# A change to a kernel

A Trainium2 kernel in raw Bass. Each change is traced through the code before it is run; then its result is given, and at the end why.

## The inputs

From the reference program:

~~~python
kernel_name = 'mk_conv_seq_d2_conv_nhwc256_r4_bc0e19'
~~~

The reference program's inputs, by name, type and shape:

~~~text
x: float32 [16, 56, 56, 64]
L0_conv_gamma: float32 [64]
L0_conv_beta: float32 [64]
L1_conv_n1_g: float32 [64]
L1_conv_n1_b: float32 [64]
L1_conv_n2_g: float32 [64]
L1_conv_n2_b: float32 [64]
L1_conv_w1: float32 [2, 8, 8, 8]
L1_conv_b1: float32 [2, 8, 8]
L1_conv_w2: float32 [2, 8, 8, 8]
L1_conv_b2: float32 [2, 8, 8]
L1_conv_mw1: float32 [64, 256]
L1_conv_mb1: float32 [256]
L1_conv_mw2: float32 [256, 64]
L1_conv_mb2: float32 [64]
~~~

## The kernel

This version passes the check below. Parts that the changes do not touch are left out, as marked.

~~~python
from contextlib import ExitStack
import numpy as np
import concourse.bass as bass
from concourse import mybir
F32 = mybir.dt.float32
F32R = mybir.dt.float32r
I32 = mybir.dt.int32
ALU = mybir.AluOpType
ACT = mybir.ActivationFunctionType
AX_X = mybir.AxisListType.X
B, H, W, C = 16, 56, 56, 64
N_TOK = B * H * W
NB = 8
BS = C // NB
HID = 4 * C
KF = H // 2 + 1
PAIRS = B // 2
ROWS = 2 * H
RP = 128
FREE = W * C
WP = W // 2
CH = C // 2
KR = 2 * KF
KHP = (KF + 1) // 2
SPEC = KF * KF
EPS_COV, EPS_LN, LAM = 1e-3, 1e-5, 0.01
HH = HID // 2
RSQRT_GUESS = 1597463007.0
SLICES = 7
SW = W // SLICES
S1, S2, L1, L2, INVW, FIN, B_CHUNKS = 0, 8, 16, 24, 32, 40, 48
A_CHUNKS = 14
BANK_X, BANK_M, BANK_HID = 0, 3, 4
def first(i):
    return i == 0
def last_pair(i):
    return i == PAIRS - 1
L1_DVE = (1, 3, 5, 7)
B_READERS = [("act",)] * B_CHUNKS
# ... lines 40 to 44 left out
def b_done(who, k):
    return sum(who in readers for readers in B_READERS[:k + 1])
B_ACT, B_DVE = (b_done(who, B_CHUNKS - 1) for who in ("act", "dve"))
X_BESIDE = {1: [[0], [], [1], []], 2: [[2], [], [3], []], 3: [[4], [5], [6], []]}
def x_bank(i, k):
    if i == 0:
        return 5 + k % 2
    return BANK_M if i == 1 and k % 2 == 1 else BANK_X
def before_in_bank(banks):
    last = {b: k for k, b in enumerate(banks)}
    out = []
    for k, b in enumerate(banks):
        out.append((last[b], k <= last[b] and b not in banks[:k]))
        last[b] = k
    return out
B_BANK = [(1, 2, 4, 5, 6, 7)[k % 6] if k < L2 else 1 + k % 2 for k in range(B_CHUNKS)]
FIRST_WHITEN = (0, 1, 2, 3, 4, 5, 6)
Y0_DVE = 40
WIDE = 4
ORDER = (4, 0, 1, 2, 3, 5, 6, 7)
WHITEN = (BANK_X,) * 5 + (1, 2)
B_BEFORE = before_in_bank(B_BANK)
def mlp_order(i):
    order = [("n2", 0), ("n2", 1)] if last_pair(i) else [("n2", 0)]
    for s in range(SLICES):
        order += [("hid", s, m, v) for m in range(2) for v in range(2)]
        if last_pair(i):
            order += [("out", s - 2)] * (s > 1) + [("mlp", s - 1)] * (s > 0) + [("n2", s + 2)] * (s < SLICES - 2)
        else:
            order += [("mlp", s - 1)] * (s > 0) + [("n2", s + 1)] * (s < SLICES - 1) + [("out", s - 1)] * (s > 0)
    if last_pair(i):
        return order + [("mlp", SLICES - 1), ("out", SLICES - 2), ("out", SLICES - 1)]
    return order + [("mlp", SLICES - 1), ("out", SLICES - 1)]
def mlp_bank(i, what):
    if what[0] == "hid":
        return BANK_HID + 2 * what[2] + what[3]
    if last_pair(i):
        return {"n2": BANK_X, "mlp": (BANK_M, 2)[what[1] % 2], "out": 1}[what[0]]
    return BANK_X if i == PAIRS - 2 and what == ("out", SLICES - 2) else BANK_M
class MlpChunks:
    def __init__(self, i):
        self.order = mlp_order(i)
        self.at = {what: k for k, what in enumerate(self.order)}
        self.bank = [mlp_bank(i, what) for what in self.order]
        self.before = before_in_bank(self.bank)
        self.act_done = {what: n + 1 for n, what in enumerate(what for what in self.order if what[0] != "out")}
CH_MLP = [MlpChunks(i) for i in range(PAIRS)]
C_CHUNKS = len(CH_MLP[0].order)
C_ACT, C_DVE = len(CH_MLP[0].act_done), SLICES
def out_done(s):
    return s + 1
CONST_COLS = {"ident": 128, "below": C, "minus": C, "f1": KR, "f2": KR, "invw": 112, "invh": 2 * RP,
              "mask1": 256, "mask2": 128}
PARAM_COLS = {"w1": 512, "w2": 256, "mw1": HID, "mw2": 2 * C, "beta": C, "g1": C, "b1": C, "mb2": 1,
              "fb2": 128, "gamma": 1, "g2": 1, "b2": 1, "fb1": 2, "mb1": 2, "g1c": 2, "b1c": 2}
def offsets(cols):
    at, out = 0, {}
    for name, n in cols.items():
        out[name] = (at, at + n)
        at += n
    return out, at
def build(nc, x, consts, params, out):
# ... lines 107 to 110 left out
    with ExitStack() as ctx:
        def sb(name, shape, dtype=F32):
            return ctx.enter_context(nc.sbuf_tensor(name, shape, dtype))
        def sem(name):
            return ctx.enter_context(nc.semaphore(name))
        cst = sb("cst", [128, c_n])
        prm = sb("prm", [128, p_n])
        def cc(name, rows=128):
            return cst[0:rows, c_at[name][0]:c_at[name][1]]
        def pp(name, rows=128):
            return prm[0:rows, p_at[name][0]:p_at[name][1]]
# ... lines 122 to 129 left out
        CW = 130
# ... lines 131 to 148 left out
        psum = ctx.enter_context(nc.psum_tensor("psum", [128, 8, 512], F32))
# ... lines 150 to 179 left out
        DV_IDENT = 3
        DV_GRAM = DV_IDENT + 3
        DV_ROW = DV_GRAM + 1
        DV_NEG = DV_ROW + 2
        DV_COV = DV_NEG + 2
        DV_ELIM = DV_COV + 4 * (C - 1) - 1
        DV_DIAG = DV_ELIM + 3
        DV_W = DV_DIAG + 1 + 3 * 3 + 2
        DV_WY = DV_W + 2
# ... lines 189 to 214 left out
        def quarter(q, cols):
            return slice(q * WP // 4 * cols, (q + 1) * WP // 4 * cols)
        def bc(ap2, n):
            return ap2.unsqueeze(2).broadcast_to((RP, n, C))
        def row(name, n):
            return pp(name, RP).unsqueeze(1).broadcast_to((RP, n, C))
        def half_h(k):
            return h_w[:, :, :, k * WP:(k + 1) * WP]
        def row_h(name):
            return pp(name, RP).unsqueeze(2).broadcast_to((RP, C, W))
        def layer_1_parts(k):
            part, half, b = k // 4, k // 2 % 2, k % 2
            a, z = L1_PARTS[part]
            t = bank[B_BANK[L1 + k]][:, 0:(z - a) * KF]
            return [(o_v[C * b:C * b + C, half, s, a:z, :], t[C * s:C * s + C, :].rearrange("p (k w) -> p k w", w=KF),
                     pp("fb1")[C * s:C * s + C, half:half + 1]) for s in range(2)]
        with nc.Block() as block:
# ... lines 232 to 250 left out
                def load(p):
                    src = x_v[ORDER[p]]
                    sp.dma_start(xin[:], src).then_inc(x_in, 16)
                def store(p, s):
                    sp.wait_ge(c_dve, p * C_DVE + out_done(s))
                    o = out_v[ORDER[p]]
                    for b in range(2):
                        sp.dma_start(o[H * b:H * b + H, s * SW * C:(s + 1) * SW * C],
                                     oslice[C * b:C * b + H, s % 2, :]).then_inc(stored[s % 2], 16)
# ... lines 260 to 288 left out
                def scale_and_bias(i):
                    h3 = h_nat.rearrange("p (c w) -> p c w", w=W)
                    pool.wait_ge(norm1_step, 4 * i + 4)
                    nc.gpsimd.tensor_tensor(h3, h3, row_h("g1"), ALU.mult).then_inc(h_scaled, 1)
                    pool.wait_ge(h_scaled, i)
                    nc.gpsimd.tensor_tensor(h3, h3, row_h("b1"), ALU.add).then_inc(h_ready, 1)
                def first_residual():
                    h3 = h_nat.rearrange("p (c w) -> p c w", w=W)
                    y3, r3 = (t.rearrange("p (w c) -> p w c", c=C) for t in (ybuf[:], rf[0]))
                    pool.wait_ge(norm1_step, 4)
                    nc.gpsimd.tensor_tensor(r3, y3, row("b1", W), ALU.add).then_inc(r_begun, 1)
                    pool.wait_ge(pe_b, S2)
                    nc.gpsimd.tensor_tensor(h3, h3, row_h("g1"), ALU.mult).then_inc(h0_scaled, 1)
                    pool.wait_ge(r_begun, 1)
                    pool.wait_ge(h0_scaled, 1)
                    nc.gpsimd.tensor_tensor(r4[0], r4[0], h_tok, ALU.add).then_inc(r_ready, 1)
                def residual(i):
                    pool.wait_ge(h_ready, i)
                    for k in range(2):
                        ws = slice(k * WP, (k + 1) * WP)
                        if i > 1:
                            pool.wait_ge(c_dve, (i - 2) * C_DVE + out_done(3 + 3 * k))
                        nc.gpsimd.tensor_tensor(r4[i % 2][:, ws], h_tok[:, ws], y4[:, ws], ALU.add).then_inc(r_ready, 1)
                def shrunk_sum(i):
                    for c in range(8):
                        half, k = c // 4, c % 4
                        n = L2_KH[k] * C
                        pool.wait_ge(shrunk, i * 8 + c + 1)
                        yk = y_w[:, half, 8 * k:8 * k + L2_KH[k]]
                        a, b = (m[:, c % L2_BUFS, 0:n].rearrange("p (k b j) -> p k b j", b=2, j=CH) for m in (layer2, clamped))
                        nc.gpsimd.tensor_tensor(yk, a, b, ALU.subtract).then_inc(y_ready, 1)
# ... lines 320 to 330 left out
            def _(dve):
                def rsqrt_newton(r, v, t, link):
                    link(nc.vector.tensor_scalar(r.bitcast(I32), v.bitcast(I32), -0.5, RSQRT_GUESS, ALU.mult, ALU.add))
                    for _ in range(3):
                        link(nc.vector.tensor_tensor(t, r, r, ALU.mult))
                        link(nc.vector.scalar_tensor_tensor(t, v, -0.5, t, ALU.mult, ALU.mult))
                        link(nc.vector.scalar_tensor_tensor(r, t, 1.5, r, ALU.add, ALU.mult))
                def covariance_and_factor():
                    count = [0]
                    def link(ins, wait=True):
                        ins.then_inc(s_dve, 1)
                        count[0] += 1
                        if wait:
                            dve.wait_ge(s_dve, count[0])
# ... lines 345 to 349 left out
                    def centred(t, cols_out, cols_in):
                        n = (cols_in.stop - cols_in.start) // (2 * C)
                        return nc.vector.tensor_tensor(
                            cent[t % 2][0:ROWS, cols_out].rearrange("p (w k) -> p w k", k=CW)[:, :, 1:1 + 2 * C].rearrange("p w (t c) -> p w t c", t=2),
                            xbuf[t % 4][0:ROWS, cols_in].rearrange("p (w t c) -> p w t c", t=2, c=C),
                            pilot[0:ROWS, :].unsqueeze(1).unsqueeze(1).broadcast_to((ROWS, n, 2, C)),
                            ALU.subtract)
                    def centre(t):
                        dve.wait_ge(s_x[t % 4], 16 * (t // 4) + (0 if t % 4 == 0 else 16))
                        if t >= 2:
                            dve.wait_ge(s_gram, t - 1)
                        centred(t, slice(0, WP * CW), slice(0, FREE)).then_inc(s_cent, 1)
# ... lines 362 to 424 left out
                            wy[C * v:C * v + C, C * v:C * v + C].rearrange("p (j h) -> p h j", h=2),
                            wt_ps.rearrange("p (h j) -> p h j", h=2)))
                    assert count[0] == DV_WY
                def folded_weights():
                    dve.wait_ge(s_mlp_ps, 2)
                    nc.vector.tensor_tensor(hbias[:], hb_ps, pp("mb1"), ALU.add).then_inc(s_mlp, 1)
                    nc.vector.scalar_tensor_tensor(mw1s[:], mwm_ps, -float(ROWS) / C, mw1s[:], ALU.mult, ALU.add).then_inc(s_mlp, 1)
                def masked_weights():
                    dve.wait_ge(s_cst, 16)
                    for s in range(2):
                        for h in range(2):
                            cols = slice(256 * s + 128 * h, 256 * s + 128 * h + 128)
                            nc.vector.tensor_tensor(w1s[:, cols], pp("w1")[:, cols], cc("mask1")[:, 128 * s:128 * s + 128],
                                                    ALU.mult).then_inc(s_masked, 1)
                    for h in range(2):
                        nc.vector.tensor_tensor(w2s[:, 128 * h:128 * h + 128], pp("w2")[:, 128 * h:128 * h + 128], cc("mask2"),
                                                ALU.mult).then_inc(s_masked, 1)
                LN_LINKS = (17, 15)
                def stat_w(src, ws):
                    for w in ws:
                        last = nc.vector.bn_stats(stats[:, w, :], src[:, w * C:(w + 1) * C])
                    return last
                def mean_rstd(i, ln, half=None):
                    count = [1]
                    ws = slice(0, W) if half is None else slice(WP * half, WP * half + WP)
                    def link(ins):
                        ins.then_inc(ln_step[ln], 1)
                        count[0] += 1
                        return count[0]
                    def need(n):
                        dve.wait_ge(ln_step[ln], i * LN_LINKS[ln] + n + (LN_LINKS[ln] if half == 1 else 0))
                    need(1)
                    me, ve, mo, vo = (stats[:, ws, j] for j in (1, 2, 4, 5))
                    mean, dev, var, rstd, t = (small[:, 5 * ln + j, ws] for j in range(5))
                    a = link(nc.vector.tensor_tensor(dev, me, mo, ALU.subtract))
                    link(nc.vector.scalar_tensor_tensor(var, ve, C * EPS_LN, vo, ALU.add, ALU.add))
                    if ln == 0:
                        b = link(nc.vector.tensor_tensor(mean, me, mo, ALU.add))
                    need(a)
                    a = link(nc.vector.scalar_tensor_tensor(dev, dev, 0.25, dev, ALU.mult, ALU.mult))
                    if ln == 0:
                        need(b)
                        link(nc.vector.tensor_scalar(mean, mean, 0.5, None, ALU.mult))
                    need(a)
                    need(link(nc.vector.scalar_tensor_tensor(var, var, 1.0 / C, dev, ALU.mult, ALU.add)))
                    rsqrt_newton(rstd, var, t, lambda ins: need(link(ins)))
                    assert count[0] == LN_LINKS[ln]
                def norm_count(i, n):
                    return i * 4 + n
                def half_w(t, k):
                    return t[:, k * WP * C:(k + 1) * WP * C].rearrange("p (w c) -> p w c", c=C)
                def multiply_rstd(i, k):
                    nc.vector.tensor_tensor(half_w(n2, k), half_w(rf[i % 2], k), bc(small[:, 8, k * WP:(k + 1) * WP], WP),
                                            ALU.mult).then_inc(n2_ready, 1)
                def ln1_stats(i, parts):
                    dve.wait_ge(whitened, (i + 1) * 7)
                    for q in parts:
                        last = stat_w(ybuf, range(7 * q, 7 * q + 7))
                        if q == 7:
                            last.then_inc(ln_step[0], 1)
                def ln1_subtract(i, k):
                    ws = slice(k * WP, (k + 1) * WP)
                    if i == 1 and k == 0:
                        dve.wait_ge(r_ready, 1)
                    nc.vector.tensor_tensor(h_tok[:, ws], ybuf[:].rearrange("p (w j h) -> p w j h", j=CH, h=2)[:, ws],
                                            small[:, 0, ws].unsqueeze(2).unsqueeze(2).broadcast_to((RP, WP, CH, 2)),
                                            ALU.subtract).then_inc(norm1_step, 1)
                def ln1_rstd(i, k):
                    dve.wait_ge(norm1_step, norm_count(i, 2 * k + 1))
                    nc.vector.tensor_tensor(half_h(k), half_h(k),
                                            small[:, 3, k * WP:(k + 1) * WP].unsqueeze(1).unsqueeze(1).broadcast_to((RP, CH, 2, WP)),
                                            ALU.mult).then_inc(norm1_step, 1)
                def ln2(i):
                    mean_rstd(i, 1)
                    if i < PAIRS - 2:
                        ev_whiten(i + 2, [0])
                    for k in range(2):
                        multiply_rstd(i, k)
                def ev_whiten(i, ks):
                    if i == 1:
                        dve.wait_ge(r_begun, 1)
                    else:
                        dve.wait_ge(r_ready, 2 * i - 1)
                    for k in ks:
                        dve.wait_ge(pe_a, i * A_CHUNKS + 7 + k + 1)
                        nc.vector.tensor_tensor(
                            ybuf[:, k * 512:(k + 1) * 512].rearrange("p (w c) -> p w c", c=C),
                            bank[WHITEN[k]].rearrange("p (w c) -> p w c", c=C),
                            row("beta", 8), ALU.add).then_inc(whitened, 1)
                def ev_layer_1(i):
                    for k in L1_DVE:
                        dve.wait_ge(pe_b, i * B_CHUNKS + L1 + k + 1)
                        for dst, src, bias in layer_1_parts(k):
                            last = nc.vector.tensor_scalar(dst, src, bias, 0.0, ALU.add, ALU.max)
                        last.then_inc(b_dve, 1)
                def ev_layer_2(i, cs):
                    for c in cs:
                        half, k = c // 4, c % 4
                        dve.wait_ge(pe_b, i * B_CHUNKS + L2 + c + 1)
                        if c >= L2_BUFS or i > 0:
                            dve.wait_ge(y_ready, i * 8 + c - L2_BUFS + 1)
                        n = L2_KH[k] * C
                        nc.vector.tensor_tensor(
                            layer2[:, c % L2_BUFS, 0:n].rearrange("p (k m) -> p k m", m=C),
                            bank[B_BANK[L2 + c]][:, 0:n].rearrange("p (k m) -> p k m", m=C),
                            pp("fb2")[:, C * half:C * half + C].unsqueeze(1).broadcast_to((128, n // C, C)),
                            ALU.add).then_inc(b_dve, 1)
                        dve.wait_ge(b_dve, i * B_DVE + b_done("dve", L2 + c))
                        nc.vector.tensor_scalar(clamped[:, c % L2_BUFS, 0:n], layer2[:, c % L2_BUFS, 0:n], LAM, -LAM,
                                                ALU.min, ALU.max).then_inc(shrunk, 1)
                def ev_mlp(i, s):
                    k = CH_MLP[i].at["out", s]
                    dve.wait_ge(pe_c, i * C_CHUNKS + k + 1)
                    uses = 4 if s % 2 == 0 else 3
                    if s >= 2 or i > 0:
                        dve.wait_ge(stored[s % 2], 32 * (i * uses + s // 2))
                    nc.vector.tensor_tensor(
                        oslice[:, s % 2, :].rearrange("p (w h j) -> p w h j", h=2, j=CH),
                        bank[CH_MLP[i].bank[k]].rearrange("p (w h j) -> p w h j", h=2, j=CH),
                        rf[i % 2][:, s * SW * C:(s + 1) * SW * C].rearrange("p (w j h) -> p w h j", h=2, j=CH),
                        ALU.add).then_inc(c_dve, 1)
                def ev_inv_h(i, ks):
                    for k in ks:
                        if k == 0:
                            dve.wait_ge(r_ready, 2 * i + 1)
                        dve.wait_ge(pe_b, i * B_CHUNKS + FIN + k + 1)
                        q, h, c2 = k // 4, k // 2 % 2, k % 2
                        r = rf[i % 2].rearrange("p (w d j h) -> p w d j h", j=CH // 2, d=2, h=2)[:, q * WP:(q + 1) * WP, c2, :, h]
                        nc.vector.tensor_tensor(r, bank[B_BANK[FIN + k]][:, 0:7 * C].rearrange("p (w j) -> p w j", w=WP),
                                                r, ALU.add).then_inc(b_dve, 1)
                def ln2_stats(i, k):
                    dve.wait_ge(b_dve, i * B_DVE + b_done("dve", FIN + 4 * (k // 4) + 3))
                    last = stat_w(rf[i % 2], range(7 * k, 7 * k + 7))
                    if k == 7 or k == 3 and last_pair(i):
                        last.then_inc(ln_step[1], 1)
                def step(i, ahead, behind):
                    def slice_(s, e0, e1, e2, e3):
                        e0()
                        e1()
                        e2()
                        if behind and s > 0:
                            ev_mlp(i - 1, s - 1)
                        e3()
                    def next_(what, *args):
                        if ahead:
                            what(i + 1, *args)
                    if behind:
                        ln2_stats(i - 1, 4)
                        if i > 1:
                            ev_mlp(i - 2, SLICES - 1)
                        for k in range(5, 8):
                            ln2_stats(i - 1, k)
                        ln2(i - 1)
                    next_(ev_whiten, [1] if behind else [0, 1])
                    ev_layer_1(i)
                    if i == 0:
                        folded_weights()
                    slice_(0, lambda: next_(ev_whiten, [2, 3, 4]), lambda: next_(ev_whiten, [5]),
                           lambda: next_(ev_whiten, [6]), lambda: next_(ln1_stats, [0]))
                    slice_(1, lambda: ev_layer_2(i, [0]), lambda: (ev_layer_2(i, [1]), next_(ln1_stats, [1])),
                           lambda: ev_layer_2(i, [2]), lambda: (ev_layer_2(i, [3]), next_(ln1_stats, [2])))
                    slice_(2, lambda: (ev_layer_2(i, [4]), next_(ln1_stats, [3])),
                           lambda: (ev_layer_2(i, [5]), next_(ln1_stats, [4])),
                           lambda: ev_layer_2(i, [6]), lambda: (ev_layer_2(i, [7]), next_(ln1_stats, [5])))
                    slice_(3, lambda: next_(ln1_stats, [6, 7]), lambda: next_(mean_rstd, 0),
                           lambda: next_(ln1_subtract, 0), lambda: None)
                    slice_(4, lambda: next_(ln1_rstd, 0), lambda: next_(ln1_subtract, 1), lambda: None,
                           lambda: next_(ln1_rstd, 1))
                    slice_(5, lambda: ev_inv_h(i, [0, 1]), lambda: None, lambda: ev_inv_h(i, [2, 3]), lambda: None)
                    if ahead:
                        slice_(6, lambda: ev_inv_h(i, [4, 5]), lambda: (ln2_stats(i, 0), ln2_stats(i, 1)),
                               lambda: ev_inv_h(i, [6, 7]), lambda: (ln2_stats(i, 2), ln2_stats(i, 3)))
                def last_mlp(i):
                    for k in range(4):
                        ln2_stats(i, k)
                    ev_inv_h(i, [4, 5])
                    mean_rstd(i, 1, 0)
                    multiply_rstd(i, 0)
                    ev_mlp(i - 1, SLICES - 2)
                    ev_inv_h(i, [6, 7])
                    ev_mlp(i - 1, SLICES - 1)
                    for k in range(4, 8):
                        ln2_stats(i, k)
                    mean_rstd(i, 1, 1)
                    multiply_rstd(i, 1)
                    for s in range(SLICES):
                        ev_mlp(i, s)
                def first_h():
                    for k in range(7):
                        dve.wait_ge(whitened, k + 1)
                        last = stat_w(ybuf, range(8 * k, 8 * k + 8))
                    last.then_inc(ln_step[0], 1)
                    mean_rstd(0, 0)
                    late, early = slice(Y0_DVE, W), slice(0, Y0_DVE)
                    nc.vector.scalar_tensor_tensor(small[:, 4, late], small[:, 0, late], -1.0, small[:, 3, late],
                                                   ALU.mult, ALU.mult).then_inc(h0_shift, 1)
                    y4 = ybuf[:].rearrange("p (w j h) -> p w j h", j=CH, h=2)
                    mean, rstd = (small[:, j, early].unsqueeze(2).unsqueeze(2).broadcast_to((RP, Y0_DVE, CH, 2)) for j in (0, 3))
                    nc.vector.tensor_tensor(h_tok[:, early], y4[:, early], mean, ALU.subtract).then_inc(h0_sub, 1)
                    dve.wait_ge(h0_sub, 1)
                    nc.vector.tensor_tensor(h_tok[:, early], h_tok[:, early], rstd, ALU.mult).then_inc(norm1_step, 2)
                    masked_weights()
                covariance_and_factor()
                first_h()
                step(0, True, False)
                for i in range(1, PAIRS - 1):
                    step(i, True, True)
                step(PAIRS - 1, False, True)
                last_mlp(PAIRS - 1)
            @block.tensor
            def _(pe):
                def covariance():
                    pe.wait_ge(s_ones, 1)
                    pe.wait_ge(s_first[0], 16)
                    nc.tensor.matmul(pil, pilot_w[:], xin[:, 0:C], start=True, stop=True).then_inc(s_pilot, 1)
                    def gram_tile(t):
                        for w in range(WP):
                            if t in (0, PAIRS - 1) and w % 7 == 0 and w < 21:
                                pe.wait_ge(s_cent_part, w // 7 + (1 if t == 0 else 4))
                            if w == (21 if t in (0, PAIRS - 1) else 0):
                                pe.wait_ge(s_cent, t + 1)
                            pair = cent[t % 2][0:ROWS, w * CW:w * CW + CW]
                            if t < WIDE:
                                last = nc.tensor.matmul(gram, pair[:, 1:1 + 2 * C], pair, start=(t == 0 and w == 0), stop=False,
                                                        skip_group_check=True)
                                continue
                            for v in range(2):
                                cols = slice(v * (C + 1), (v + 1) * (C + 1))
                                last = nc.tensor.matmul(gram[C * v:C * v + C, cols], pair[:, 1 + C * v:1 + C * v + C], pair[:, cols],
                                                        start=False, stop=False, skip_group_check=True)
                        last.then_inc(s_gram, 1)
                    for t in range(PAIRS):
                        gram_tile(t)
                        if t == 0:
                            pe.wait_ge(s_beta, 16)
# ... lines 660 to 670 left out
                def mean_column():
                    pe.wait_ge(s_dve, DV_COV)
                    nc.tensor.matmul(mcol_ps, rowd[:, 2 * C:4 * C], ident[0:1, 0:1], start=True, stop=True).then_inc(s_negm, 1)
                def beta_rows(k):
                    nc.tensor.matmul(bank[FIRST_WHITEN[k]], one_row[:],
                                     beta_row[:].unsqueeze(1).broadcast_to((1, 8, C)), start=True, stop=False,
                                     skip_group_check=True)
                def folded_weights():
                    pe.wait_ge(s_mw1, 1)
                    pe.wait_ge(a_act, 2 * 7)
                    for m in range(2):
                        last = nc.tensor.matmul(hb_ps[:, m:m + 1], pp("mw1", C)[:, HH * m:HH * m + HH], pp("b2", C),
                                                start=True, stop=True)
                    last.then_inc(s_mlp_ps, 1)
                    nc.tensor.matmul(mwm_ps, pilot_w[0:C, :], mw1s[0:C, :], start=True, stop=True).then_inc(s_mlp_ps, 1)
# ... lines 686 to 698 left out
                            mean_column()
                    pe.wait_ge(s_dve, DV_ELIM)
                    for k in (5, 6):
                        beta_rows(k)
                    pe.wait_ge(s_negm, 2)
                    pe.wait_ge(s_dve, DV_W)
                    nc.tensor.transpose(wt_ps, ediag[:], ident[0:C, 0:C]).then_inc(s_pe, 1)
                def free_b(i, k):
                    j, earlier = B_BEFORE[k]
                    if earlier:
                        if B_BANK[k] >= BANK_HID and i > 1:
                            pe.wait_ge(c_act, (i - 2) * C_ACT + CH_MLP[i - 2].act_done["hid", SLICES - 1, 1, 1])
                        if i == 0:
                            return bank[B_BANK[k]]
                        i = i - 1
                    if "act" in B_READERS[j]:
                        pe.wait_ge(b_act, i * B_ACT + b_done("act", j))
                    if "dve" in B_READERS[j]:
                        pe.wait_ge(b_dve, i * B_DVE + b_done("dve", j))
                    return bank[B_BANK[k]]
                def free_c(i, what):
                    mine = CH_MLP[i]
                    j, earlier = mine.before[mine.at[what]]
                    if not earlier:
                        if mine.order[j][0] == "out":
                            pe.wait_ge(c_dve, i * C_DVE + out_done(mine.order[j][1]))
                        else:
                            pe.wait_ge(c_act, i * C_ACT + mine.act_done[mine.order[j]])
                    elif what[0] == "hid" and last_pair(i):
                        pe.wait_ge(c_act, (i - 1) * C_ACT + CH_MLP[i - 1].act_done["hid", SLICES - 1, what[2], what[3]])
                    elif what[0] == "n2" and last_pair(i):
                        pe.wait_ge(c_dve, (i - 1) * C_DVE + out_done(SLICES - 2))
                    elif i > 0:
                        pe.wait_ge(c_act, i * C_ACT)
                        pe.wait_ge(c_dve, i * C_DVE)
                        if last_pair(i):
                            pe.wait_ge(b_dve, PAIRS * B_DVE)
                    return bank[mine.bank[mine.at[what]]]
                def transpose_x(i, ks):
                    if 0 in ks:
                        pe.wait_ge(*((x_in, 16 * i) if i > 0 else (s_x[0], 16)))
                    for k in ks:
                        if i == 0:
                            if k == 1:
                                pe.wait_ge(s_pilot_sb, 1)
                            if k > 1:
                                pe.wait_ge(a_act, k - 1)
                        elif i == 1:
                            pe.wait_ge(*((whitened, 1 + 3 * k) if k < 2 else (a_act, 7 + k - 1)))
                        elif k > 0:
                            pe.wait_ge(a_act, i * 7 + k)
                        elif i > 1:
                            pe.wait_ge(whitened, (i - 1) * 7 + 5)
                        t = bank[x_bank(i, k)]
                        for j in range(4):
                            w = 4 * k + j
                            last = nc.tensor.transpose(t[:, j * ROWS:(j + 1) * ROWS], xin[:, w * 128:w * 128 + 128],
                                                       ident[0:ROWS, 0:ROWS])
                        last.then_inc(pe_a, 1)
                def whiten(i, ks):
                    pe.wait_ge(*((a_act, i * 7 + 7) if i > 0 else (x0_ready, 1)))
                    for k in ks:
                        if i > 0 and 0 < k < 5:
                            pe.wait_ge(whitened, i * 7 + k)
                        t = bank[(WHITEN if i > 0 else FIRST_WHITEN)[k]]
                        for j in range(4):
                            w = 4 * k + j
                            last = nc.tensor.matmul(t[:, j * 128:(j + 1) * 128], xT[:, w * RP:(w + 1) * RP],
                                                    wy[:], start=(i > 0), stop=True, skip_group_check=(i == 0))
                        last.then_inc(pe_a, 1)
                def dft_h(i):
                    if i == 0:
                        pe.wait_ge(norm1_step, 4)
                    else:
                        pe.wait_ge(h_ready, i)
                    for k in range(0, 8, 2):
                        if i > 1 and k == 4:
                            mlp_out(i - 2, SLICES - 1)
                        if i > 1 and k == 6:
                            turn_out(i - 2, SLICES - 1)
                        t = [free_b(i, S1 + k + b) for b in range(2)]
                        for j in range(8):
                            for b in range(2):
                                for h in range(2):
                                    one = nc.tensor.matmul(t[b][C * h:C * h + H, j * KR:(j + 1) * KR],
                                                           h_w[C * b:C * b + H, 4 * k + j, h, :], cc("f1")[C * b:C * b + H, :],
                                                           start=True, stop=True)
                                if j == 7:
                                    one.then_inc(pe_b, 1)
                def dft_w(i):
                    pe.wait_ge(b_act, i * B_ACT + b_done("act", S2 - 1))
                    for k in range(0, 8, 2):
                        t = [free_b(i, S2 + k + h) for h in range(2)]
                        n = min(8, KF - 4 * k)
                        for j in range(n):
                            at = (4 * k + j) * 128
                            for h in range(2):
                                for b in range(2):
                                    one = nc.tensor.matmul(t[h][C * b:C * b + C, j * KR:(j + 1) * KR],
                                                           u_r[C * h:C * h + H, at + C * b:at + C * b + C], cc("f2")[C * h:C * h + H, :],
                                                           start=True, stop=True)
                                if j == n - 1:
                                    one.then_inc(pe_b, 1)
                def layer_1(i):
                    if i == 0:
                        pe.wait_ge(s_masked, 6)
                    for k in range(0, 8, 2):
                        part, half = k // 4, k // 2 % 2
                        pe.wait_ge(b_act, i * B_ACT + b_done("act", S2 + 3 if part == 0 else L1 - 1))
                        a, z = L1_PARTS[part]
                        t = [free_b(i, L1 + k + b) for b in range(2)]
                        for s in range(2):
                            for b in range(2):
                                one = nc.tensor.matmul(t[b][:, 0:(z - a) * KF],
                                                       w1s[C * b:C * b + C, 256 * s + 128 * half:256 * s + 128 * half + 128],
                                                       p_v[C * b:C * b + C, s, half, a:z, :].rearrange("p k w -> p (k w)"),
                                                       start=(s == 0), stop=(s == 1))
                                if s == 1:
                                    one.then_inc(pe_b, 1)
                def layer_2(i, c):
                    half, k = c // 4, c % 4
                    if c < 2 and i < PAIRS - 1:
                        pe.wait_ge(whitened, (i + 1) * 7 + 6 + c)
                    t = free_b(i, L2 + c)
                    for j in range(L2_KH[k]):
                        at = (half * KF + 8 * k + j) * KR
                        for r in range(2):
                            last = nc.tensor.matmul(t[C * r:C * r + C, j * C:j * C + C], o_g[:, at:at + C],
                                                    w2s[:, 128 * half + C * r:128 * half + C * r + C],
                                                    start=True, stop=True)
                    last.then_inc(pe_b, 1)
                def inv_w(i, ks):
                    for k in ks:
                        pe.wait_ge(y_ready, i * 8 + 4 * (k // 4) + 4)
                        t = free_b(i, INVW + k)
                        for j in range(4):
                            last = nc.tensor.matmul(t[:, j * 112:j * 112 + 112], y_v[:, 4 * k + j, :], cc("invw"),
                                                    start=True, stop=True)
                        last.then_inc(pe_b, 1)
                def inv_h(i, k):
                    q, h = k // 2, k % 2
                    pe.wait_ge(b_act, i * B_ACT + b_done("act", INVW + 4 * h + 3))
                    t = [free_b(i, FIN + 2 * k + d) for d in range(2)]
                    for m in range(2):
                        g = g_v[:, m, h, q * WP:(q + 1) * WP, :].rearrange("p w j -> p (w j)")
                        for d in range(2):
                            rows = slice(C * d, C * d + KR)
                            one = nc.tensor.matmul(t[d][:, 0:7 * C], cc("invh")[rows, RP * m:RP * m + RP], g[rows],
                                                   start=(m == 0), stop=(m == 1))
                            if m == 1:
                                one.then_inc(pe_b, 1)
                def transpose_n(i, s):
                    if s == 0:
                        pe.wait_ge(n2_ready, 2 * i + 1)
                    if s == 3:
                        pe.wait_ge(n2_ready, 2 * i + 2)
                    t = free_c(i, ("n2", s))
                    for j in range(4):
                        w = 4 * s + j
                        last = nc.tensor.transpose(t[:, j * RP:(j + 1) * RP], n2[:, w * 128:w * 128 + 128], ident)
                    last.then_inc(pe_c, 1)
                def mlp_in(i, s):
                    pe.wait_ge(c_act, i * C_ACT + CH_MLP[i].act_done["n2", s])
                    for m, v in ((0, 0), (0, 1), (1, 0), (1, 1)):
                        t = free_c(i, ("hid", s, m, v))
                        nc.tensor.matmul(t[:, 0:4 * ROWS], mw1s[C * v:C * v + C, HH * m:HH * m + HH],
                                         n2T[C * v:C * v + C, s % 2, :], start=True, stop=True).then_inc(pe_c, 1)
                def mlp_out(i, s):
                    t = free_c(i, ("mlp", s))
                    pe.wait_ge(c_act, i * C_ACT + CH_MLP[i].act_done["hid", s, 1, 1])
                    for m in range(2):
                        for v in range(2):
                            last = nc.tensor.matmul(t[C * v:C * v + C, 0:4 * ROWS], pp("mw2")[:, C * m:C * m + C],
                                                    hid[:, s % 2, m, v, :], start=(m == 0), stop=(m == 1))
                    last.then_inc(pe_c, 1)
                def turn_out(i, s):
                    t = free_c(i, ("out", s))
                    pe.wait_ge(c_act, i * C_ACT + CH_MLP[i].act_done["mlp", s])
                    for w in range(SW // 2):
                        last = nc.tensor.transpose(t[:, w * 128:w * 128 + 128], mlp_t[:, w * RP:(w + 1) * RP], ident)
                    last.then_inc(pe_c, 1)
                def mlp(i, s, fill):
                    mlp_in(i, s)
                    if s > 0:
                        mlp_out(i, s - 1)
                    fill(0)
                    fill(1)
                    if s < SLICES - 1:
                        transpose_n(i, s + 1)
                    fill(2)
                    if s > 0:
                        turn_out(i, s - 1)
                    fill(3)
                def step(i, ahead, ahead2, behind):
                    def slice_(s, fill):
                        if behind:
                            mlp(i - 1, s, fill)
                        else:
                            for j in range(4):
                                fill(j)
                    def whiten_next(j):
                        if ahead and j < 3:
                            whiten(i + 1, [4 + j])
                    def and_x(s, what):
                        def both(j):
                            what(j)
                            if ahead2:
                                transpose_x(i + 2, X_BESIDE[s][j])
                        return both
                    dft_h(i)
                    if ahead:
                        whiten(i + 1, [0])
                    dft_w(i)
                    if ahead:
                        whiten(i + 1, [1])
                    layer_1(i)
                    if i == 0:
                        folded_weights()
                    if ahead:
                        whiten(i + 1, [2])
                    pe.wait_ge(b_act, i * B_ACT + b_done("act", L2 - 1))
                    pe.wait_ge(b_dve, i * B_DVE + b_done("dve", L2 - 1))
                    if behind:
                        transpose_n(i - 1, 0)
                    if ahead:
                        whiten(i + 1, [3])
                    slice_(0, whiten_next)
                    slice_(1, and_x(1, lambda j: layer_2(i, j)))
                    slice_(2, and_x(2, lambda j: layer_2(i, 4 + j)))
                    slice_(3, and_x(3, lambda j: inv_w(i, [j])))
                    slice_(4, lambda j: inv_w(i, [4 + j]))
                    if behind:
                        mlp_in(i - 1, 5)
                        mlp_out(i - 1, 4)
                    inv_h(i, 0)
                    if behind:
                        transpose_n(i - 1, 6)
                    inv_h(i, 1)
                    if behind:
                        turn_out(i - 1, 4)
                        mlp_in(i - 1, 6)
                    inv_h(i, 2)
                    if behind:
                        mlp_out(i - 1, 5)
                    if not ahead:
                        turn_out(i - 1, 5)
                        mlp_out(i - 1, 6)
                    inv_h(i, 3)
                    if behind:
                        turn_out(i - 1, 5 if ahead else 6)
                def last_mlp(i):
                    transpose_n(i, 0)
                    transpose_n(i, 1)
                    for s in range(SLICES):
                        mlp_in(i, s)
                        if s > 1:
                            turn_out(i, s - 2)
                        if s > 0:
                            mlp_out(i, s - 1)
                        if s < SLICES - 2:
                            transpose_n(i, s + 2)
                    mlp_out(i, SLICES - 1)
                    turn_out(i, SLICES - 2)
                    turn_out(i, SLICES - 1)
                covariance()
                factor()
                pe.wait_ge(s_cst, 16)
                pe.wait_ge(s_prm, 16)
                pe.wait_ge(s_dve, DV_WY)
                pe.wait_ge(s_ones, MEMSETS)
                whiten(0, range(7))
                transpose_x(1, range(7))
                step(0, True, True, False)
                for i in range(1, PAIRS - 2):
                    step(i, True, True, True)
                step(PAIRS - 2, True, False, True)
                step(PAIRS - 1, False, False, True)
                last_mlp(PAIRS - 1)
            @block.scalar
            def _(act):
                def ev_x(i, ks):
                    for k in ks:
                        act.wait_ge(pe_a, i * A_CHUNKS + k + 1)
                        nc.scalar.activation(xT_v[:, 4 * k:4 * k + 4], bank[x_bank(i, k)][:, 0:4 * ROWS].rearrange("p (w b r) -> p w b r", b=2, r=H),
                                             ACT.Identity, bias=negm[:]).then_inc(a_act, 1)
                def ev_dft_h(i):
                    for k in range(8):
                        if i > 1 and k == 4:
                            ev_mlp_t(i - 2, SLICES - 1)
                        act.wait_ge(pe_b, i * B_CHUNKS + S1 + k + 1)
                        js = slice(8 * (k // 2), 8 * (k // 2) + 8)
                        nc.scalar.copy(u_v[:, :, k % 2, :, js], bank[B_BANK[S1 + k]][0:C + H, 0:8 * KR].rearrange(
                            "p (j k s) -> p k s j", j=8, s=2)).then_inc(b_act, 1)
                def ev_dft_w(i):
                    for k in range(8):
                        act.wait_ge(pe_b, i * B_CHUNKS + S2 + k + 1)
                        h, n = k % 2, min(8, KF - 8 * (k // 2))
                        t = bank[B_BANK[S2 + k]][:, 0:n * KR].rearrange("p (k s w) -> p s k w", s=2, w=KF)
                        out = p_v[:, :, h, 8 * (k // 2):8 * (k // 2) + n, :]
                        if i > 0:
                            nc.scalar.copy(out, t).then_inc(b_act, 1)
                            continue
                        last = nc.scalar.activation(out, t, ACT.Identity, scale=pp("g1c")[:, h:h + 1])
                        if k < 2:
                            last.then_inc(p_first, 1)
                            act.wait_ge(p_first, k + 1)
                            last = nc.scalar.activation(out[:, 0, 0, 0:1], t[:, 0, 0, 0:1], ACT.Identity,
                                                        bias=b1_dc[:, h:h + 1], scale=pp("g1c")[:, h:h + 1])
                        last.then_inc(b_act, 1)
                def ev_layer_1(i):
                    for k in range(8):
                        if k not in L1_DVE:
                            act.wait_ge(pe_b, i * B_CHUNKS + L1 + k + 1)
                            for dst, src, bias in layer_1_parts(k):
                                last = nc.scalar.activation(dst, src, ACT.Relu, bias=bias)
                            last.then_inc(b_act, 1)
                def ev_inv_w(i, ks):
                    for k in ks:
                        act.wait_ge(pe_b, i * B_CHUNKS + INVW + k + 1)
                        nc.scalar.copy(g_v[:, :, k // 4, :, 4 * (k % 4):4 * (k % 4) + 4],
                                       bank[B_BANK[INVW + k]][:, 0:448].rearrange("p (j w m) -> p m w j", j=4, m=2)).then_inc(b_act, 1)
                def ev_n2(i, s):
                    k = CH_MLP[i].at["n2", s]
                    act.wait_ge(pe_c, i * C_CHUNKS + k + 1)
                    if s > 1:
                        act.wait_ge(pe_c, i * C_CHUNKS + CH_MLP[i].at["hid", s - 2, 1, 1] + 1)
                    nc.scalar.copy(n2T[:, s % 2, :].rearrange("p (w b r) -> p w b r", b=2, r=H), bank[CH_MLP[i].bank[k]].rearrange(
                        "p (w b r) -> p w b r", b=2, r=C)[:, :, :, 0:H]).then_inc(c_act, 1)
                def gelu(i, s, m):
                    for v in range(2):
                        k = CH_MLP[i].at["hid", s, m, v]
                        act.wait_ge(pe_c, i * C_CHUNKS + k + 1)
                        nc.scalar.activation(hid[:, s % 2, m, v, :], bank[CH_MLP[i].bank[k]][:, 0:4 * ROWS], ACT.Gelu,
                                             bias=hbias[:, m:m + 1]).then_inc(c_act, 1)
                def ev_mlp_t(i, s):
                    k = CH_MLP[i].at["mlp", s]
                    act.wait_ge(pe_c, i * C_CHUNKS + k + 1)
                    if s > 0:
                        act.wait_ge(pe_c, i * C_CHUNKS + CH_MLP[i].at["out", s - 1] + 1)
                    nc.scalar.activation(mlp_t_v, bank[CH_MLP[i].bank[k]][:, 0:4 * ROWS].rearrange("p (w b r) -> p w b r", b=2, r=H), ACT.Identity,
                                         bias=pp("mb2")).then_inc(c_act, 1)
                def last_mlp(i):
                    ev_mlp_t(i - 1, SLICES - 1)
                    ev_n2(i, 0)
                    ev_n2(i, 1)
                    for s in range(SLICES):
                        gelu(i, s, 0)
                        gelu(i, s, 1)
                        if s > 0:
                            ev_mlp_t(i, s - 1)
                        if s < SLICES - 2:
                            ev_n2(i, s + 2)
                    ev_mlp_t(i, SLICES - 1)
                def mlp(i, s, fill):
                    gelu(i, s, 0)
                    gelu(i, s, 1)
                    if s > 0:
                        ev_mlp_t(i, s - 1)
                    fill(0)
                    fill(1)
                    if s < SLICES - 1:
                        ev_n2(i, s + 1)
                    fill(2)
                    fill(3)
                def step(i, ahead2, behind):
                    def slice_(s, fill):
                        if behind:
                            mlp(i - 1, s, fill)
                        else:
                            for j in range(4):
                                fill(j)
                    def x_next(s, j):
                        if ahead2:
                            ev_x(i + 2, X_BESIDE[s][j])
                    def first_inv_w(j):
                        ev_inv_w(i, [j])
                        x_next(3, j)
                    ev_dft_h(i)
                    ev_dft_w(i)
                    ev_layer_1(i)
                    if behind:
                        ev_n2(i - 1, 0)
                    slice_(0, lambda j: None)
                    slice_(1, lambda j: x_next(1, j))
                    slice_(2, lambda j: x_next(2, j))
                    slice_(3, first_inv_w)
                    slice_(4, lambda j: ev_inv_w(i, [4 + j]))
                    slice_(5, lambda j: None)
                    slice_(6, lambda j: None)
                act.wait_ge(s_ones, MEMSETS + 2)
                for k in range(7):
# ... lines 1090 to 1121 left out
MEMSETS = 8
# ... lines 1123 to 1127 left out
    def put(name, m):
        c[:m.shape[0], at[name][0]:at[name][1]] = m.reshape(m.shape[0], -1)
# ... lines 1130 to 1173 left out
def layout(i):
    at, n = offsets(PARAM_COLS)
    p = np.zeros((128, n), np.float32)
    def put(name, m):
        p[:m.shape[0], at[name][0]:at[name][1]] = m.reshape(m.shape[0], -1)
    def rows(v):
        return np.broadcast_to(v.reshape(1, -1), (128, v.size))
    def mix(v):
        return v.reshape(2, CH, -1).transpose(1, 0, 2).reshape(v.shape)
    G = CH // BS
# ... lines 1184 to 1198 left out
    put("mw1", np.tile(mix(i["L1_conv_mw1"]), (2, 1)))
# ... lines 1200 to 1203 left out
    put("mb2", np.tile(i["L1_conv_mb2"], 2).reshape(128, 1))
# ... lines 1205 to 1214 left out
    put("g2", np.tile(mix(i["L1_conv_n2_g"]), 2).reshape(128, 1))
    put("b2", np.tile(mix(i["L1_conv_n2_b"]), 2).reshape(128, 1))
# ... lines 1217 to 1220 left out
def kernel(**inputs):
    import numpy as _np
    import concourse.bacc as _bacc
    from concourse.bass_utils import run_bass_kernel_spmd as _run
    i = {k: _np.asarray(v) for k, v in inputs.items()}
    arrays = {"x_dram": _np.ascontiguousarray(i["x"]), "consts_dram": constants(), "params_dram": layout(i)}
    nc = _bacc.Bacc("TRN2", target_bir_lowering=False, num_devices=1)
    aps = {k: nc.dram_tensor(k, v.shape, F32, kind="ExternalInput").ap() for k, v in arrays.items()}
    out = nc.dram_tensor("out_dram", (B, H, W, C), F32, kind="ExternalOutput").ap()
    build(nc, aps["x_dram"], aps["consts_dram"], aps["params_dram"], out)
    r = _run(nc, [arrays], core_ids=[0])
    return r.results[0]["out_dram"]
~~~

## The check

Each version is built for the chip and then run in the instruction-level simulator with its race detector on. The run must end, and the outputs must be finite and agree with the reference within bounds. A version can fail by a data race, a semaphore race, a deadlock, NaN or inf, wrong values, a read of memory that it has not written, or a refusal by the build. The simulator fills memory that was never written with NaN and refuses most reads of bytes that still belong to an earlier tile. The race detector takes semaphore waits and drains, with what follows from them, as order. Queue order serves between TensorE's matmuls and transposes, except in the row-tile case below; on another engine it does not order a compute instruction's write after an earlier compute instruction's read, whatever the distance. It also counts as data races, when nothing orders them, two engines on one PSUM bank and 32-partition quadrant, reads included; two matmuls from different row tiles of one tiling mode into one bank and quadrant; and two Pool instructions in which different Q7 cores both read or both write the same 16 partitions, the cores being counted from each operand's start partition. A wait on an engine's compute instruction covers its earlier compute instructions. Most reads of SBUF or PSUM bytes last written under another tensor's name are refused, padding included.

## Change 1, to the kernel above

~~~diff
--- before.py
+++ after.py
@@ -498,8 +498,7 @@
                     mean_rstd(i, 1)
                     if i < PAIRS - 2:
                         ev_whiten(i + 2, [0])
-                    for k in range(2):
-                        multiply_rstd(i, k)
+                    multiply_rstd(i, 0)
                 def ev_whiten(i, ks):
                     if i == 1:
                         dve.wait_ge(r_begun, 1)
@@ -569,18 +568,21 @@
                         if ahead:
                             what(i + 1, *args)
                     if behind:
-                        ln2_stats(i - 1, 4)
+                        for k in range(4, 8):
+                            ln2_stats(i - 1, k)
                         if i > 1:
                             ev_mlp(i - 2, SLICES - 1)
-                        for k in range(5, 8):
-                            ln2_stats(i - 1, k)
                         ln2(i - 1)
+                    def second_half():
+                        if behind:
+                            multiply_rstd(i - 1, 1)
+                        next_(ln1_stats, [0])
                     next_(ev_whiten, [1] if behind else [0, 1])
                     ev_layer_1(i)
                     if i == 0:
                         folded_weights()
                     slice_(0, lambda: next_(ev_whiten, [2, 3, 4]), lambda: next_(ev_whiten, [5]),
-                           lambda: next_(ev_whiten, [6]), lambda: next_(ln1_stats, [0]))
+                           lambda: next_(ev_whiten, [6]), second_half)
                     slice_(1, lambda: ev_layer_2(i, [0]), lambda: (ev_layer_2(i, [1]), next_(ln1_stats, [1])),
                            lambda: ev_layer_2(i, [2]), lambda: (ev_layer_2(i, [3]), next_(ln1_stats, [2])))
                     slice_(2, lambda: (ev_layer_2(i, [4]), next_(ln1_stats, [3])),
@@ -772,9 +774,9 @@
                     else:
                         pe.wait_ge(h_ready, i)
                     for k in range(0, 8, 2):
+                        if i > 1 and k == 2:
+                            mlp_out(i - 2, SLICES - 1)
                         if i > 1 and k == 4:
-                            mlp_out(i - 2, SLICES - 1)
-                        if i > 1 and k == 6:
                             turn_out(i - 2, SLICES - 1)
                         t = [free_b(i, S1 + k + b) for b in range(2)]
                         for j in range(8):
@@ -983,7 +985,7 @@
                                              ACT.Identity, bias=negm[:]).then_inc(a_act, 1)
                 def ev_dft_h(i):
                     for k in range(8):
-                        if i > 1 and k == 4:
+                        if i > 1 and k == 2:
                             ev_mlp_t(i - 2, SLICES - 1)
                         act.wait_ge(pe_b, i * B_CHUNKS + S1 + k + 1)
                         js = slice(8 * (k // 2), 8 * (k // 2) + 8)
~~~

### Trace

1. Hunks in order.
- `ln2` now ends in `multiply_rstd(i, 0)` alone. It touches `n2`, `rf`, `small[:, 8]`, `n2_ready`.
- DVE `step`: all four `ln2_stats(i - 1, 4..7)` precede `ev_mlp(i - 2, 6)`. It touches `stats`, `ln_step[1]`, `oslice`, `c_dve`.
- `second_half` runs `multiply_rstd(i - 1, 1)` as the fourth part of slice 0, before `ln1_stats(i + 1, [0])`.
- PE `dft_h`: `mlp_out(i - 2, 6)` goes from k = 4 to k = 2, `turn_out(i - 2, 6)` from k = 6 to k = 4. It touches bank 3, `hid`, `mlp_t`, `pe_c`.
- ACT `ev_dft_h`: `ev_mlp_t(i - 2, 6)` goes from k = 4 to k = 2. It touches bank 3, `mlp_t`, `c_act`.

2. Is each half multiplied exactly once per pair? `ln2(i - 1)` runs for i = 1..7, so half 0 is made for pairs 0..6. `second_half` is passed to `slice_(0, ...)` unconditionally and tests only `behind`, so half 1 is made for pairs 0..6, including step 7 where `ahead` is false. Pair 7 is done by `last_mlp` with both calls. In step 0, `behind` is false and only `ln1_stats(1, [0])` runs. The order on `n2_ready` is 1, 2, 3, 4, ..., 13, 14, then 15, 16, matching `2 * i + 1` and `2 * i + 2`.

3. Does any reader see half 1 too early? `transpose_n(i, s)` reads columns 512s to 512s+512, and half 1 begins at 28 * 64 = 1792. s = 0, 1, 2 end at 1536, and s = 3 covers 1536..2048. The wait for s = 3 is `n2_ready, 2 * i + 2`, so every column at or above 1792 is guarded.

4. Can the later half 1 close a cycle? In step i, DVE must first pass `ev_whiten(i + 1, [6])`, which needs `pe_a` from `whiten(i + 1, [6])`. PE issues that in slice 0 at `fill(2)`, after `mlp_in(i - 1, 0)` and `transpose_n(i - 1, 1)`. Those need only half 0 and ACT work. `transpose_n(i - 1, 3)` sits in PE slice 2. DVE slice 0 does not depend on PE slice 2, as `ev_layer_2` only comes in slice 1. `ev_layer_1` needs the PE's L1 chunks, which precede slice 0. In step 7 the whitening is absent and only `ev_layer_1` precedes. There is no cycle.

5. Are the inputs of the delayed multiply intact? `small[:, 8]` is written by `mean_rstd(i - 1, 1)` and its last `need` waits for the final link. Between it and slice 0 come `ev_whiten` and `ev_layer_1`, which write `ybuf` and `o_v`; `folded_weights` runs only at i = 0. `mean_rstd(i + 1, 0)` in slice 3 writes rows 0 to 4 of `small`, not 5 to 9. The next write to row 8 is in step i + 1 (or `last_mlp`). Before it DVE waits on `b_dve` counts of later instructions, for example in `ev_layer_2`, and a wait on an engine's compute instruction covers its earlier compute instructions, so the read is ordered.

6. `rf[(i - 1) % 2]` half 1: Pool's `residual(i + 1)` overwrites it. For k = 0 it waits for `c_dve` (i - 1) * 7 + 4 and for k = 1 for (i - 1) * 7 + 7. Those come from `ev_mlp(i - 1, 3)` and `ev_mlp(i - 1, 6)`, both issued on DVE after the moved multiply (slice 4 of step i, and step i + 1). The waits therefore cover the multiply.

7. `n2` half 1, write after PE's reads for pair i - 2: DVE has already executed `ev_mlp(i - 2, 6)`, whose `pe_c` wait is for the last chunk of that pair. All transposes of pair i - 2 are earlier on PE and covered. For i = 1 there is no earlier pair. The buffer's live range only shrinks, so a later first write asks for no additional space.

8. `ln2_stats` ahead of `ev_mlp`: k = 4..7 wait for `b_dve` through FIN + 7 of pair i - 1. Those instructions were issued in slice 6 of the previous DVE step, so the wait can be met. `stats` columns 28..55 were last read by `mean_rstd(i, 0)` in slice 3, whose later `need` waits order those reads. k = 7 still increments `ln_step[1]` once, and `need(1)` follows. Afterwards `ln1_stats(i + 1, [0])` rewrites `stats` columns 0..6, after the links of `mean_rstd(i - 1, 1)` were waited for.
`ev_mlp(i - 2, 6)` still precedes `ln2(i - 1)`. That matters because `ev_whiten(i + 1, [0])` waits for `r_ready` 2i + 1, which needs `residual(i)`, which waits for `c_dve` (i - 2) * 7 + 7. The order is kept, so no deadlock appears there.

9. PE at k = 2, i = 2: `free_c(0, ("mlp", 6))`. The tail of the order is hid 6 four times, mlp 5, out 5, mlp 6, out 6. The preceding user of bank 3 is out 5, so the wait is `c_dve` = 6, made by `ev_mlp(0, 5)` in slice 6 of DVE step 1. `act_done["hid", 6, 1, 1]` comes from ACT's slice 6 of step 1. Both are in earlier steps and neither relies on S1 chunks 2 or 3. For i = 7 the pair is 5, again a plain pair with bank 3; `BANK_X` for ("out", 5) applies only to pair 6.

10. Does ACT's new place match? ACT evacuates S1 chunks 0 and 1, then waits for mlp 6. PE has issued chunks 0 and 1 and next issues mlp 6 before chunks 2 and 3. PE then issues chunks 2 and 3 (banks 4, 5), whose `free_b` waits concern pair i - 1's chunks and gelu of pair i - 2, both past. At k = 4 `turn_out` waits for `act_done["mlp", 6]`, which ACT gives right after mlp 6, needing no chunk 2 or 3. Chunk 6 (bank 1) waits for chunk 0's ACT read, already issued. No cycle.
Had only PE or only ACT moved the picture could differ, but they moved together.

11. Counter order: `pe_c` still goes mlp 6, out 6, then n2 0 of pair i - 1. `c_act` still goes mlp 5, mlp 6, then n2 0. The indices in `MlpChunks` hold.

12. Bank conflicts: `B_BANK` holds 1, 2, 4, 5, 6, 7 only, and `x_bank` gives 3 only for pair 1, whose use is over before step 2. In dft_h, bank 3 therefore has only mlp 6 (PE write, ACT read) and out 6 (PE write after `c_act`, DVE read after `pe_c`). The next user `transpose_n(i - 1, 0)` waits for full `c_act` and `c_dve`; in step 7 the pair is 6, with the same branch. Row tiles: `mlp_out` contracts 128 rows into a bank that dft_h's 56-row matmuls never touch.

13. `mlp_t` is overwritten by `ev_mlp_t(i - 2, 6)` after its wait for ("out", 5) in `pe_c`, issued at the end of PE step i - 1. `hid[:, 0]` is next written by gelu of pair i - 1 slice 0, whose `pe_c` wait comes after mlp 6. Both are ordered. Placement of these buffers is declared in lines left out; nothing printed shows an overlap.

14. Weighing: no fault was found. The riskiest new access is the late `multiply_rstd(i - 1, 1)` into `n2`, closed by `pe.wait_ge(n2_ready, 2 * i + 2)` at s == 3 for its reader and by the `c_dve` wait in `residual` for `rf`. The handshake in bank 3 is closed by `free_c` and the matching move on ACT. The forecast is that the version passes.

Verdict before the run: it passes the check (chance of passing: 95 in 100).

### Result

The version passed the check. It also gave the right result on a Trainium2 chip.

## Why change 1 passed

A near version deadlocked:

~~~text
DeadlockException: Deadlock detected!
simulate(): machine quiescent with 44 timeline(s) still parked — deadlock:
  core 0 I-100: parked on SemWait { wait: SyncWait { sync_type: semaphore, id: 142, ant_name: Some("c_dve"), wait_mode: sem_ge_imm, wait_value: Some(7), wait_reg: None }, receive_overhead_ns: 0 }
  core 0 I-10496: parked on SemWait { wait: SyncWait { sync_type: semaphore, id: 135, ant_name: Some("pe_b"), wait_mode: sem_ge_imm, wait_value: Some(113), wait_reg: None }, receive_overhead_ns: 8 }
[cut]
~~~

From that version to this one:

~~~diff
--- before.py
+++ after.py
@@ -499,6 +499,4 @@
                     if i < PAIRS - 2:
                         ev_whiten(i + 2, [0])
-                    if i > 0:
-                        ev_mlp(i - 1, SLICES - 1)
                     multiply_rstd(i, 0)
                 def ev_whiten(i, ks):
@@ -573,4 +571,6 @@
                         for k in range(4, 8):
                             ln2_stats(i - 1, k)
+                        if i > 1:
+                            ev_mlp(i - 2, SLICES - 1)
                         ln2(i - 1)
                     def second_half():
@@ -775,7 +775,7 @@
                         pe.wait_ge(h_ready, i)
                     for k in range(0, 8, 2):
+                        if i > 1 and k == 2:
+                            mlp_out(i - 2, SLICES - 1)
                         if i > 1 and k == 4:
-                            mlp_out(i - 2, SLICES - 1)
-                        if i > 1 and k == 6:
                             turn_out(i - 2, SLICES - 1)
                         t = [free_b(i, S1 + k + b) for b in range(2)]
@@ -986,5 +986,5 @@
                 def ev_dft_h(i):
                     for k in range(8):
-                        if i > 1 and k == 4:
+                        if i > 1 and k == 2:
                             ev_mlp_t(i - 2, SLICES - 1)
                         act.wait_ge(pe_b, i * B_CHUNKS + S1 + k + 1)
~~~

The easiest place to break was the order of `ev_mlp(i - 2, SLICES - 1)` and `ln2(i - 1)` on DVE. `ln2(i - 1)` contains `ev_whiten(i + 1, [0])`, which waits for `r_ready` 2i + 1. Pool's `residual(i)` gives that count only after `c_dve` reaches (i - 2) * 7 + 7, and `ev_mlp(i - 2, 6)` makes that increment. This version issues it first, so the chain ends.

The near version issued `ev_mlp` inside `ln2`, after `ev_whiten(i + 2, [0])`. At step 2 DVE waits for `r_ready` 5, Pool for `c_dve` 7, and the seventh increment sits behind DVE's wait. The message shows a park on `c_dve` 7, likely Pool's or a waiter of the same count such as `store`. Its `pe_b` 113 is 2 * 48 + 16 + 1, likely ACT's first layer-1 wait. PE is likely held before it by `whiten(3, [1])`, which needs `whitened` 22 from the blocked `ev_whiten(3, [0])`.

The rule comes from the code: an instruction queued behind a wait cannot supply what the wait needs. The two `dft_h` hunks move PE and ACT together and do not enter this cycle. Undoing only them was not run.

The trace in hindsight. The forecast was right. Step 8 decided it: it names the chain from `ev_whiten(i + 1, [0])` through `residual(i)` to `c_dve` (i - 2) * 7 + 7, exactly the near version's cycle.

Step 4 has a false clause: "Those need only half 0 and ACT work". For i > 1 `mlp_in(i - 1, 0)` takes its hid banks through `free_c`, which also waits for `c_dve` (i - 1) * 7, DVE work by `ev_mlp(i - 2, 6)`. DVE issues that before `ln2(i - 1)`, so the conclusion stands.

Step 13 rests on left-out buffer declarations, and step 10's `free_b` waits rest partly on left-out `B_READERS` lines. The pass settles both for this schedule in the simulator.

To carry over. When an evacuation is moved past another block on the same engine, follow each wait in that block through the other engines and check that none needs the moved instruction's own increment.
